# A change to a kernel

A Trainium2 kernel in raw Bass. Each change is traced through the code before it is run; then its result is given, and at the end why.

## The inputs

From the reference program:

~~~python
kernel_name = 'mk_perceiver_d4_seqx_r8_11f6d2'
~~~

The reference program's inputs, by name, type and shape:

~~~text
x: float32 [64, 32, 128]
ctx_1024: float32 [64, 257, 128]
mask_1xSxS2_ff0: float32 [1, 32, 257]
mask_BxS2_ik0: int32 [64, 257]
L0_xattn_kernel_q: float32 [1, 1, 128, 128]
L0_xattn_kernel_k: float32 [1, 1, 128, 128]
L0_xattn_kernel_v: float32 [1, 1, 128, 128]
L0_xattn_bias_q: float32 [128]
L0_xattn_bias_k: float32 [128]
L0_xattn_bias_v: float32 [128]
L0_attn_Wqkv: float32 [128, 384]
L0_attn_Wproj: float32 [128, 128]
L0_attn_cascade_w: float32 [15]
L0_ffn_centroids: float32 [8, 128]
L0_ffn_ln_g: float32 [8, 128]
L0_ffn_ln_b: float32 [8, 128]
L0_ffn_w1: float32 [8, 512, 128]
L0_ffn_b1: float32 [8, 512]
L0_ffn_w2: float32 [8, 128, 512]
L0_ffn_b2: float32 [8, 128]
L1_xattn_Wq: float32 [128, 1024]
L1_xattn_bq: float32 [1024]
L1_xattn_Wk: float32 [128, 1024]
L1_xattn_bk: float32 [1024]
L1_xattn_Wv: float32 [128, 1024]
L1_xattn_bv: float32 [1024]
L1_xattn_Wo: float32 [1024, 128]
L1_xattn_bo: float32 [128]
L1_attn_Wq: float32 [1024, 128]
L1_attn_Wk: float32 [1024, 128]
L1_attn_Wv: float32 [1024, 128]
L1_attn_Wa: float32 [1024, 128]
L1_attn_ba: float32 [1024]
L1_attn_Wb: float32 [16, 128]
L1_attn_bb: float32 [16]
L1_attn_Wg: float32 [16, 128]
L1_attn_bg: float32 [16]
L1_attn_WaR: float32 [1024, 128]
L1_attn_baR: float32 [1024]
L1_attn_Wo: float32 [128, 1024]
L1_attn_ln_w: float32 [128]
L1_attn_ln_b: float32 [128]
L1_ffn_weight: float32 [128, 128]
L1_ffn_bias: float32 [128]
L2_xattn_q_w: float32 [128, 128]
L2_xattn_q_b: float32 [128]
L2_xattn_k_w: float32 [128, 128]
L2_xattn_k_b: float32 [128]
L2_xattn_v_w: float32 [128, 128]
L2_xattn_v_b: float32 [128]
L2_attn_wq: float32 [128, 16, 64]
L2_attn_bq: float32 [16, 64]
L2_attn_wk: float32 [128, 16, 64]
L2_attn_bk: float32 [16, 64]
L2_attn_wv: float32 [128, 16, 64]
L2_attn_bv: float32 [16, 64]
L2_attn_wo: float32 [16, 64, 128]
L2_attn_bo: float32 [128]
L2_ffn_gate_w: float32 [16, 128]
L2_ffn_Wg: float32 [16, 512, 128]
L2_ffn_Wu: float32 [16, 512, 128]
L2_ffn_Wd: float32 [16, 128, 512]
L2_ffn_Sg: float32 [256, 128]
L2_ffn_Su: float32 [256, 128]
L2_ffn_Sd: float32 [128, 256]
L3_xattn_Wq: float32 [128, 128]
L3_xattn_bq: float32 [128]
L3_xattn_Aq: float32 [16, 128]
L3_xattn_Bq: float32 [128, 16]
L3_xattn_Wf: float32 [256, 128]
L3_xattn_bf: float32 [256]
L3_xattn_Af: float32 [16, 128]
L3_xattn_Bf: float32 [256, 16]
L3_xattn_Wp: float32 [128, 128]
L3_xattn_bp: float32 [128]
L3_xattn_Ap: float32 [16, 128]
L3_xattn_Bp: float32 [128, 16]
L3_attn_Wq: float32 [128, 128]
L3_attn_Wk: float32 [128, 128]
L3_attn_Wv: float32 [128, 128]
L3_attn_Wo: float32 [128, 128]
L3_ffn_Ws: float32 [8, 128]
L3_ffn_bs: float32 [8]
L3_ffn_W1: float32 [8, 128, 128]
L3_ffn_b1: float32 [8, 128]
L3_ffn_W2: float32 [8, 128, 128]
L3_ffn_b2: float32 [8, 128]
~~~

## The kernel

This version passes the check below. Parts that the changes do not touch are left out, as marked.

~~~python
from contextlib import ExitStack
import concourse.bass as bass
import numpy as np
from concourse import mybir
PHASES = (0, 1, 2, 3, 4, 5, 6, 7, 8, 9, 10, 11)
F32 = mybir.dt.float32
BF16 = mybir.dt.bfloat16
I32 = mybir.dt.int32
ALU = mybir.AluOpType
ACT = mybir.ActivationFunctionType
AX = mybir.AxisListType
ds = bass.ds
B, T, D = 64, 32, 128
N = B * T
S2 = 257
KC, NKC = 86, 3
SP2 = KC * NKC
H = 16
CH = 512
NCH = N // CH
TB = 128 // T
GROUPS, STRIP = B // 4, 9
# ... lines 23 to 65 left out
    def __init__(self, eng, sem, i=0, per=0, base=0):
        self.eng, self.sem, self.i, self.per, self.base, self.n = eng, sem, i, per, base, 0
# ... lines 68 to 74 left out
class Core:
    def __init__(self, nc, ctx, arr, out):
        self.nc, self.ctx, self.arr, self.out = nc, ctx, arr, out
# ... lines 78 to 80 left out
        self.psum = ctx.enter_context(nc.psum_tensor("psum", [128, 8, 512], F32))
        self.ps = [self.psum[:, k, :] for k in range(8)]
        self.ln_calls, self.arrivals, self.stored = 0, None, False
    def sb(self, name, shape, dt=F32, ctx=None):
        return (ctx or self.ctx).enter_context(self.nc.sbuf_tensor(name, shape, dt))
    def sem(self, name):
        return self.nc.alloc_semaphore(name=name)
    def const(self, name, rows=128):
        o, w = CONST[name]
        return self.c[:rows, o:o + w]
# ... lines 91 to 101 left out
    def __init__(self, k, ph, weights=None, src=None, affine=None, base=0, bufs=None, behind=None, free=None, rows=False):
# ... lines 103 to 225 left out
def l0_xattn(k):
    nc, ph, nm = k.nc, ExitStack(), "l0x_"
    s = {n: k.sem(nm + n) for n in ("pad", "bias", "q_mm", "q", "kp_mm", "kp", "v_mm", "v0", "v", "sc_mm", "sc",
                                    "turned", "o_mm", "x")}
    ctx_in = [k.sem(nm + f"ctx{j}") for j in range(2)]
    groups, width, third = B // 4, STRIP * 32, STRIP // 3
    with ph:
# ... lines 233 to 236 left out
        mask = k.sb(nm + "mask", [128, S2], ctx=ph)
        q = k.sb(nm + "q", [128, N], ctx=ph)
        ctxT = k.sb(nm + "ctxT", [128, 2, 4, width], ctx=ph)
# ... lines 240 to 243 left out
        kp_ps, sc_ps, v_ps, o_ps = k.ps[0], k.ps[1], k.ps[2:4], k.ps[4:8]
# ... lines 245 to 260 left out
        def _(pe):
            norm.tensor(pe)
            def keys(g, c):
# ... lines 264 to 386 left out
def l0_attn(k):
    nc, ph = k.nc, ExitStack()
    s = {n: k.sem("l0a_" + n) for n in ("set", "group", "p_mm", "turn", "qk", "v_mm", "vd", "ks", "sc_mm", "kept", "step", "shift", "exp",
                                        "att", "mean_mm", "t_mm", "t", "o_mm", "o", "out_mm", "x")}
    with ph:
# ... lines 392 to 406 left out
        mean_ps, t_ps, o_ps = k.ps[4:6], k.ps[6], k.ps[7]
# ... lines 408 to 413 left out
        def _(pe):
# ... lines 415 to 447 left out
            def turn(h, x):
                pe.wait_ge(s["att"], h * 2 + x + 1)
                if h < H - 1:
                    nc.tensor.matmul(mean_ps[x][:, :half * T], k.const("meanT"),
                                     att[:, x, h % 2].rearrange("p n s -> p (n s)"), start=True, stop=True
                                     ).then_inc(s["mean_mm"], 1)
                if h * 2 + x > 0:
                    pe.wait_ge(s["t"], h * 2 + x)
                for j in range(2):
                    mm = nc.tensor.transpose(t_ps[:, j * 128:(j + 1) * 128],
                                             att[:, x, h % 2, 4 * j:4 * j + 4].rearrange("p n s -> p (n s)"),
                                             k.const("ident"))
                mm.then_inc(s["t_mm"], 1)
# ... lines 461 to 506 left out
        def _(act):
            norm.scalar(act)
            def keys(c):
# ... lines 510 to 557 left out
        def _(dve):
# ... lines 559 to 571 left out
                    nc.vector.tensor_tensor(v3(tmp[:, n]), v3(k.ps[at + 1][:]), sin, ALU.mult).then_inc(s["turn"], 1)
# ... lines 573 to 585 left out
            def second(h, x):
                dve.wait_ge(s["exp"], h * 2 + x + 1)
# ... lines 588 to 592 left out
            nc.vector.tensor_copy(eye[:], k.const("ident")).then_inc(s["set"], 1)
# ... lines 594 to 611 left out
def l3_xattn(k):
    nc, ph = k.nc, ExitStack()
    s = {n: k.sem("l3x_" + n) for n in ("fold_mm", "fold", "set", "p_mm", "q", "ks", "vd", "sc_mm", "shift", "exp", "step",
                                        "at", "o_mm", "o", "wide_mm", "wide", "bias_mm", "bias", "out_mm", "x")}
    scale, units = float((D // H) ** -0.5), 4 * NCH
    with ph:
# ... lines 618 to 626 left out
        wf, cols = k.sb("l3x_wf", [128, 3, D], ctx=ph), k.sb("l3x_cols", [128, 6], ctx=ph)
# ... lines 628 to 634 left out
        q_ps, k_ps, v_ps, o_ps = k.ps[4], k.ps[5], k.ps[6], k.ps[7]
# ... lines 636 to 740 left out
        def _(act):
            norm.scalar(act)
            def queries(c):
# ... lines 744 to 746 left out
                nc.scalar.activation(q[:, c % 2, :], q_ps[:], ACT.Identity, scale=scale, bias=cols[:, 4:5]).then_inc(s["q"], 1)
            def keys(c):
# ... lines 749 to 764 left out
            def power(u):
                act.wait_ge(s["shift"], u + 1)
                nc.scalar.activation(a[:, u % 2, :], a[:, u % 2, :], ACT.Exp).then_inc(s["exp"], 1)
            def own(c):
# ... lines 769 to 771 left out
                nc.scalar.copy(o[:].rearrange("p g n -> p (g n)"), o_ps[:]).then_inc(s["o"], 1)
# ... lines 773 to 789 left out
        def _(dve):
# ... lines 791 to 799 left out
            def soften(u):
                dve.wait_ge(s["exp"], u + 1)
# ... lines 802 to 808 left out
            def add(c):
                dve.wait_ge(s["out_mm"], c + 1)
                x = k.X[:, c * CH:(c + 1) * CH]
                nc.vector.scalar_tensor_tensor(x, out_ps[:], cols[:, 5:6], x, ALU.add, ALU.add).then_inc(s["x"], 1)
# ... lines 813 to 816 left out
            nc.vector.tensor_scalar(cols[:, 4:5], bcol[:, 0:1], scale, None, ALU.mult).then_inc(s["set"], 1)
            nc.vector.tensor_copy(eye[:], k.const("ident")).then_inc(s["set"], 1)
# ... lines 819 to 827 left out
            nc.vector.tensor_tensor(cols[:, 5:6], o_ps[:, :1], bcol[:, 2:3], ALU.add).then_inc(s["bias"], 1)
# ... lines 829 to 838 left out
def routed_experts(k, nm, e, f4, gated, last=False):
    nc, ph, cap = k.nc, ExitStack(), 256
# ... lines 841 to 858 left out
    with ph:
        sb = lambda n, shape, dt=F32: k.sb(nm + n, shape, dt, ctx=ph)
# ... lines 861 to 869 left out
        before, each, base = sb("before", [128, e, NT + 1]), sb("each", [128, e, NT]), sb("base", [128, e, NT])
# ... lines 871 to 904 left out
        def _(pe):
            norm.tensor(pe)
            def turn(j):
                pe.wait_ge(x_in[group_of(j)], 16)
                if j >= 2:
                    pe.wait_ge(s["xe"], j - 1)
                for i in range(halves):
                    mm = nc.tensor.transpose(k.ps[j % 2][:, i * 128:(i + 1) * 128], xin[:, j, i, :D], k.const("ident"))
                mm.then_inc(s["xt_mm"], 1)
# ... lines 914 to 986 left out
        def _(dve):
            norm.vector(dve)
            step = Steps(dve, s["steps"])
            vc, tt = nc.vector, nc.vector.tensor_tensor
# ... lines 991 to 1016 left out
            else:
                step(tt(p[:], logits, bs[:].unsqueeze(1).to_broadcast([128, NT, e]), ALU.add))
                step(vc.tensor_reduce(mx[:], p[:], AX.X, ALU.max))
                tt(p[:], p[:], bc(mx[:]), ALU.subtract).then_inc(s["pick0"], 1)
# ... lines 1021 to 1029 left out
            tt(hot[:], iota, bc(mx[:]), ALU.is_equal).then_inc(s["hot"], 1)
# ... lines 1031 to 1063 left out
            if gated:
# ... lines 1065 to 1070 left out
                tt(k.X[:], k.X[:], k.XN[:], ALU.add).then_inc(s["resid"], 1)
# ... lines 1072 to 1086 left out
            def results(j):
# ... lines 1088 to 1092 left out
                if gated:
                    tt(ys[:, j % 2], part, b2, ALU.add).then_inc(s["y0"], 1)
# ... lines 1095 to 1098 left out
                else:
                    tt(ys[:, j % 2], part, b2, ALU.add).then_inc(s["y"], halves)
# ... lines 1101 to 1105 left out
            for c in range(NCH):
                dve.wait_ge(s["turn_mm"], c + 1)
                x = k.X[:, c * CH:(c + 1) * CH]
                tt(x, x, k.ps[c][:], ALU.add).then_inc(s["x"], 1)
# ... lines 1110 to 1139 left out
def l2_ffn(k):
    nc, ph, e, cap = k.nc, ExitStack(), 16, N * 2 // 16
# ... lines 1142 to 1155 left out
    with ph:
        sb = lambda n, shape, dt=F32: k.sb("l2f_" + n, shape, dt, ctx=ph)
# ... lines 1158 to 1189 left out
        def _(sp):
            norm.sync(sp)
            for dst, name in ((gw[:], "l2f_gw"), (cc[:], "l2f_cc"), (js[:], "l2f_js")):
                sp.dma_start(dst, k.arr[name]).then_inc(s["in"], 16)
            sp.dma_start(ws[:], k.arr["l2f_s"].rearrange("o p c -> (o p) c")).then_inc(s["sh_in"], 16)
# ... lines 1195 to 1205 left out
            for ex in range(e):
                if ex >= nw:
                    sp.wait_ge(s["y_mm"], ex - nw + 1)
                sp.dma_start(w[:, ex % nw, :], k.arr["l2f_w"][ex]).then_inc(w_in[ex % nw], 16)
# ... lines 1210 to 1216 left out
        def _(pe):
# ... lines 1218 to 1254 left out
            def turn(ex):
                pe.wait_ge(got[ex % 3], (ex // 3 + 1) * 32)
                if ex * 5 >= 3:
                    pe.wait_ge(s["unit"], ex * 5 - 2)
                for j in range(halves):
                    mm = nc.tensor.transpose(unit_ps[ex * 5 % 3][:, j * 128:(j + 1) * 128], xg[:, ex % 3, j, :D],
                                             k.const("ident"))
                mm.then_inc(s["xt_mm"], 1)
# ... lines 1263 to 1305 left out
            nc.tensor.matmul(k.ps[1][:, 16:17], lower, qtot[:], start=False, stop=True).then_inc(s["v_mm"], 1)
# ... lines 1307 to 1340 left out
        def _(act):
# ... lines 1342 to 1350 left out
            def high(ex):
# ... lines 1352 to 1356 left out
                nc.scalar.copy(cbs[:, ex % 2, :], cb).then_inc(s["cbs"], 1)
# ... lines 1358 to 1367 left out
            for c in range(NCH):
                act.wait_ge(s["rep_mm"], c + 1)
                nc.scalar.copy(rep[:, c * CH:(c + 1) * CH], k.ps[(5 + c) % 8][:]).then_inc(s["rep"], 1)
            for c in range(NCH):
                if c == NCH - 1:
                    act.wait_ge(norm.s["late"], PER)
                nc.scalar.copy(xr[:, c * 4:(c + 1) * 4, :], norm.bufs[5][:, c]).then_inc(s["row"], 1)
# ... lines 1375 to 1388 left out
        def _(dve):
# ... lines 1390 to 1458 left out
            dve.wait_ge(s["v_mm"], 1)
# ... lines 1460 to 1522 left out
def l1_ffn(k):
    nc, ph = k.nc, ExitStack()
# ... lines 1525 to 1527 left out
    with ph:
        sb = lambda n, shape, dt=F32: k.sb("l1f_" + n, shape, dt, ctx=ph)
# ... lines 1530 to 1538 left out
        xqT_ps, out_ps, turn_ps = [b.bitcast(BF16) for b in k.ps[4:6]], k.ps[6:8], k.ps[0:4]
# ... lines 1540 to 1591 left out
        def _(act):
            norm.scalar(act)
            act.wait_ge(s["w_mm"], 1)
            nc.scalar.copy(wqT[:], xqT_ps[1][:, :D]).then_inc(s["wT"], 1)
            for c in range(NCH):
                act.wait_ge(s["xqT_mm"], c + 1)
                nc.scalar.copy(xqT[:, c], xqT_ps[c % 2][:, :CH]).then_inc(s["xqT"], 1)
# ... lines 1599 to 1638 left out
def l2_attn(k):
    nc, ph, hp, w2 = k.nc, ExitStack(), H // 2, 1024
    steps = NCH * hp
    s = {n: k.sem("l2a_" + n) for n in ("v_mm", "v", "p_mm", "neg", "exp", "relu", "phi", "a_mm", "a", "y_mm", "den", "rec",
                                        "quot", "turn_mm", "ones", "y", "o_mm", "x")}
    with ph:
        wq, wk, wv = (k.sb("l2a_" + n, [128, w2], ctx=ph) for n in ("wq", "wk", "wv"))
        wo = k.sb("l2a_wo", [128, hp, D], ctx=ph)
        bq, bk = k.sb("l2a_bq", [128, hp], ctx=ph), k.sb("l2a_bk", [128, hp], ctx=ph)
        bv, bo = k.sb("l2a_bv", [128, w2], ctx=ph), k.sb("l2a_bo", [128, 1], ctx=ph)
# ... lines 1649 to 1660 stand in the diff
        block = ph.enter_context(nc.Block())
        @block.sync
        def _(sp):
            norm.sync(sp)
        @block.tensor
        def _(pe):
            norm.tensor(pe)
            def project(g):
# ... lines 1669 to 1672 left out
                for j, w in enumerate((wq, wk)):
                    nc.tensor.matmul(p_ps[j][:], w[:, n * 128:(n + 1) * 128], k.XN[:, chunk(c)], start=True, stop=True
                                     ).then_inc(s["p_mm"], 1)
            def values(piece):
# ... lines 1677 to 1679 left out
                elif piece >= 8:
# ... lines 1681 to 1684 left out
                nc.tensor.matmul(bank_of(piece)[:], k.XN[:, c * CH + t * 128:c * CH + (t + 1) * 128],
                                 wv[:, n * 512:(n + 1) * 512], start=True, stop=True).then_inc(s["v_mm"], 1)
            def weights_of(g):
                pe.wait_ge(s["phi"], 2 * g + 2)
# ... lines 1689 to 1713 stand in the diff
                if g > 0:
                    pe.wait_ge(s["y"], g)
                if piece_of(g + 3) is not None:
                    pe.wait_ge(s["v"], piece_of(g + 3) + 1)
                for t in range(4):
                    mm = nc.tensor.transpose(turn_ps[:, t * 128:(t + 1) * 128],
                                             quot[:, g % 2, t].rearrange("p h d -> p (h d)"), k.const("ident"))
                mm.then_inc(s["turn_mm"], 1)
            def out(g):
# ... lines 1723 to 1726 left out
                mm = nc.tensor.matmul(o_ps[:], wo[:, n, :], y[:, g % 2, :], start=(n == 0), stop=(n == hp - 1))
# ... lines 1728 to 1749 left out
        def _(act):
            norm.scalar(act)
            for g in range(steps + 3):
                if g < steps:
                    for j, bias in enumerate((bq, bk)):
# ... lines 1755 to 1759 left out
                        nc.scalar.activation(ex[:, g % 2, j, :], neg[:, g % 2, j, :], ACT.Exp).then_inc(s["exp"], 1)
                if g >= 3:
                    act.wait_ge(s["turn_mm"], g - 2)
                    nc.scalar.copy(y[:, (g - 3) % 2, :], turn_ps[:]).then_inc(s["y"], 1)
        @block.gpsimd
        def _(pool):
            norm.loaded(pool)
            for g in range(steps):
                for j in range(2):
                    pool.wait_ge(s["exp"], 2 * g + j + 1)
                    pool.wait_ge(s["relu"], 2 * g + j + 1)
                    if g >= 2:
                        pool.wait_ge(s["a_mm"], g - 1)
                    nc.gpsimd.tensor_tensor(phi[:, g % 2, j, :], pos[:, g % 2, j, :], ex[:, g % 2, j, :], ALU.add
                                            ).then_inc(s["phi"], 1)
        @block.vector
# ... lines 1776 to 1782 stand in the diff
                for j, bias in enumerate((bq, bk)):
                    dve.wait_ge(s["p_mm"], 2 * g + j + 1)
                    if g >= 2:
                        dve.wait_ge(s["exp"], 2 * (g - 2) + j + 1)
                    nc.vector.tensor_scalar(neg[:, g % 2, j, :], p_ps[j][:], bias[:, g % hp:g % hp + 1], 0.0, ALU.add, ALU.min
                                            ).then_inc(s["neg"], 1)
            def take_values(piece):
                c, t, n = piece // 8, piece % 8 // 2, piece % 2
                dve.wait_ge(s["v_mm"], piece + 1)
                if c >= 2:
# ... lines 1793 to 1805 stand in the diff
                    nc.vector.tensor_scalar(rden[:, 4 * i:4 * i + 4], nd[i][:, :, 64], 1e-6, None, ALU.add
                                            ).then_inc(s["den"], 1)
                dve.wait_ge(s["den"], 2 * g + 2)
                nc.vector.reciprocal(rden[:], rden[:]).then_inc(s["rec"], 1)
                dve.wait_ge(s["rec"], g + 1)
                for i in range(2):
                    tt(quot[:, g % 2, 2 * i:2 * i + 2].rearrange("p t h d -> p (t h) d"), nd[i][:, :, :64],
                       rden[:, 4 * i:4 * i + 4].unsqueeze(2).to_broadcast([128, 4, 64]), ALU.mult).then_inc(s["quot"], 1)
            def result(c):
                dve.wait_ge(s["o_mm"], c + 1)
                x = k.X[:, chunk(c)]
                nc.vector.scalar_tensor_tensor(out=x, in0=o_ps[:], scalar=bo[:], in1=x, op0=ALU.add, op1=ALU.add
# ... lines 1818 to 1823 left out
            for g in range(1, steps + 4):
                if g < steps:
                    split(g)
# ... lines 1827 to 1833 stand in the diff
                    result((g - 11) // hp)
def l3_attn(k):
    nc, ph = k.nc, ExitStack()
    s = {n: k.sem("l3a_" + n) for n in ("p_mm", "neg", "exp", "phi", "v", "kv_mm", "sum_mm", "kv", "y_mm", "rec", "y", "yt_mm",
                                        "yt", "o_mm", "x")}
    wide = D + H
    with ph:
        w = k.sb("l3a_w", [128, 4, D], ctx=ph)
        neg = k.sb("l3a_neg", [128, 2, CH], ctx=ph)
        phi = k.sb("l3a_phi", [128, 2, 2, CH], ctx=ph)
# ... lines 1844 to 1848 left out
        q_ps, k_ps, v_ps, turn_ps, kv_ps, y_ps = k.ps[0], k.ps[1], k.ps[2], k.ps[3], k.ps[4:8], k.ps[4:6]
# ... lines 1850 to 1854 left out
        def _(pe):
            norm.tensor(pe)
            def queries(c):
                if c > 0:
                    pe.wait_ge(s["phi"], c * 2)
# ... lines 1860 to 1869 left out
            def states(c):
                pe.wait_ge(s["phi"], c * 2 + 2)
# ... lines 1872 to 1897 left out
            def out(c):
# ... lines 1899 to 1904 left out
                nc.tensor.matmul(turn_ps[:], w[:, 3, :], yt[:], start=True, stop=True).then_inc(s["o_mm"], 1)
# ... lines 1906 to 1918 left out
        def _(act):
            norm.scalar(act)
            def front(c):
                for j in range(2):
                    act.wait_ge(s["neg"], c * 2 + j + 1)
                    nc.scalar.activation(neg[:, j, :], neg[:, j, :], ACT.Exp).then_inc(s["exp"], 1)
# ... lines 1925 to 1927 left out
                nc.scalar.copy(v[:].rearrange("p t d -> p (t d)"), v_ps[:]).then_inc(s["v"], 1)
            front(0)
            for c in range(NCH):
# ... lines 1931 to 1935 left out
                nc.scalar.copy(yt[:], turn_ps[:]).then_inc(s["yt"], 1)
        @block.vector
        def _(dve):
            norm.vector(dve)
            blk = k.const("blk8").unsqueeze(1).to_broadcast([128, 4, D])
# ... lines 1941 to 1945 left out
            def features(c):
                for j, bank in enumerate((q_ps, k_ps)):
                    dve.wait_ge(s["exp"], c * 2 + j + 1)
                    nc.vector.scalar_tensor_tensor(phi[:, c % 2, j, :], bank[:], 0.0, neg[:, j, :], ALU.max, ALU.add
                                                   ).then_inc(s["phi"], 1)
# ... lines 1951 to 1959 left out
            def divide(c):
                for j in range(2):
# ... lines 1962 to 1967 left out
                    nc.vector.tensor_tensor(y[:, 2 * j:2 * j + 2, :].rearrange("p t (h e) -> p t h e", h=H),
                                            x[:, :, :D].rearrange("p t (h e) -> p t h e", h=H),
                                            r.unsqueeze(3).to_broadcast([128, 2, H, D // H]), ALU.mult).then_inc(s["y"], 1)
            low(0)
            features(0)
            for c in range(NCH):
# ... lines 1974 to 1981 left out
                nc.vector.tensor_tensor(x, x, turn_ps[:], ALU.add).then_inc(s["x"], 1)
            dve.wait_ge(s["x"], NCH)
def l1_xattn(k):
    nc, ph, hp = k.nc, ExitStack(), H // 2
# ... lines 1986 to 2036 left out
def strip_attention(k, nm, wqk, bqk, wvo, bo, ph):
    nc = k.nc
    s = {n: k.sem(nm + n) for n in ("q_mm", "qx", "s_mm", "mx", "exp", "rec", "norm", "pt", "u_mm", "u", "o_mm", "x",
                                    "pad")}
    keys_in, vals_in = ([k.sem(nm + f"{n}{j}") for j in range(2)] for n in ("keys_in", "vals_in"))
    keys = k.sb(nm + "keys", [128, 2, 4, SP2], ctx=ph)
    vals = k.sb(nm + "vals", [128, 2, STRIP, D], ctx=ph)
# ... lines 2044 to 2049 left out
    cols = lambda g: slice(g * 128, g * 128 + 128)
    weigh_at, project_at = (2, 3, 4, 6, 7, 8, 10, 11, 12), (5, 9, 13, 15)
    with nc.Block() as block:
        @block.sync
        def _(sp):
            for g in range(GROUPS):
                if g >= 2:
                    sp.wait_ge(s["s_mm"], 16 * (g - 1))
                sp.dma_start(keys[:, g % 2].rearrange("p c m -> p (c m)"),
                             k.arr["ctxT"][:, g * 4 * SP2:(g + 1) * 4 * SP2]).then_inc(keys_in[g % 2], 16)
# ... lines 2060 to 2064 left out
        def _(pe):
# ... lines 2066 to 2076 left out
            def score(g, n):
# ... lines 2078 to 2082 left out
                if t >= 3:
                    pe.wait_ge(s["exp"], t - 2)
# ... lines 2085 to 2087 left out
                mm.then_inc(s["s_mm"], 1)
            def weigh(g, j):
                if j == 0:
                    pe.wait_ge(s["pt"], 16 * g + 16)
                    pe.wait_ge(vals_in[g % 2], (g // 2 + 1) * 16)
                    if g > 0:
                        pe.wait_ge(s["u"], 4 * g)
                for c in range(4):
                    r = slice(32 * c, 32 * c + 32)
                    mm = nc.tensor.matmul(u_ps[c][:], vals[r, g % 2, j, :], pt[r, g % 2, :, j, :], start=(j == 0),
                                          stop=(j == STRIP - 1))
                if j == STRIP - 1:
                    mm.then_inc(s["u_mm"], 1)
# ... lines 2101 to 2123 left out
        def _(act):
            def exp(g, n):
                t = 16 * g + n
                act.wait_ge(s["mx"], t + 1)
                if t >= 4:
                    act.wait_ge(s["pt"], t - 3)
                nc.scalar.activation(p[:, t % 4, :S2], s_ps[t % 3][:, :S2], ACT.Exp, bias=col[:, 0, t % 4:t % 4 + 1],
                                     accum_out=col[:, 1, t % 4:t % 4 + 1]).then_inc(s["exp"], 1)
            def take_u(g, c):
# ... lines 2133 to 2136 left out
                nc.scalar.copy(ub[:, c].rearrange("p h q -> p (h q)"), u_ps[c][:]).then_inc(s["u"], 1)
# ... lines 2138 to 2147 left out
        def _(dve):
            def take_queries(g, r):
                dve.wait_ge(s["q_mm"], 4 * g + r + 1)
                if g >= 2:
                    dve.wait_ge(s["s_mm"], 16 * (g - 2) + 4 * r + 4)
# ... lines 2153 to 2155 left out
            def maximum(t):
                dve.wait_ge(s["s_mm"], t + 1)
                nc.vector.tensor_reduce(col[:, 0, t % 4:t % 4 + 1], s_ps[t % 3][:, :S2], AX.X, ALU.max, negate=True
                                        ).then_inc(s["mx"], 1)
            def inverse(t):
                dve.wait_ge(s["exp"], t + 1)
                nc.vector.reciprocal(col[:, 2, t % 4:t % 4 + 1], col[:, 1, t % 4:t % 4 + 1]).then_inc(s["rec"], 1)
            def turn(t):
                g, n = divmod(t, 16)
                dve.wait_ge(s["norm"], t + 1)
                if n == 0 and g >= 2:
                    dve.wait_ge(s["u_mm"], g - 1)
                nc.vector.transpose(pt[:, g % 2, n].rearrange("p j r -> p (j r)"), p[:, t % 4, :]).then_inc(s["pt"], 1)
# ... lines 2169 to 2194 left out
                nc.gpsimd.tensor_scalar(p[:, t % 4, :S2], p[:, t % 4, :S2], col[:, 2, t % 4:t % 4 + 1], None, ALU.mult
                                        ).then_inc(s["norm"], 1)
def l2_xattn(k):
    nc, ph, nm = k.nc, ExitStack(), "l2x_"
# ... lines 2199 to 2205 stand in the diff
        w, b = k.sb("l2x_w", [128, 3, D], ctx=ph), k.sb("l2x_b", [128, 3], ctx=ph)
        q = k.sb("l2x_q", [128, N], ctx=ph)
# ... lines 2208 to 2214 stand in the diff
        pt = k.sb(nm + "pt", [KC, 2, NKC, H * T], ctx=ph)
        top, sums, rec = (k.sb(nm + n, [128, 2, 4], ctx=ph) for n in ("top", "sums", "rec"))
        lane = k.sb(nm + "lane", [128, 2, 4, T], ctx=ph)
        own, o, t = k.sb(nm + "own", [128, 2, 4, T], ctx=ph), k.sb(nm + "o", [128, 2, T], ctx=ph), k.sb(nm + "t", [128, 2, T], ctx=ph)
        s_ps, t_ps, k_ps, u_ps = k.ps[0:4], k.ps[4:6], k.ps[6], k.ps[7]
# ... lines 2220 to 2222 left out
        def since(eng, sem, i, n):
            if type(i) is int:
                if i * 2 + n > 0:
                    eng.wait_ge(sem, i * 2 + n)
            else:
                eng.wait_ge(sem, i * 2 + n)
# ... lines 2229 to 2240 left out
        def turns_of(eng, body):
            for l in range(2):
                body(0, l, True, True)
            with eng.Fori(1, turns - 1) as i:
                for l in range(2):
                    body(i, l, True, True)
            for l in range(2):
                body(turns - 1, l, l == 0, False)
        @block.sync
        def _(sp):
            norm.sync(sp)
            sp.dma_start(w[:], k.arr["l2x_w"]).then_inc(s["w"], 16)
            sp.dma_start(b[:], k.arr["l2x_b"]).then_inc(s["w"], 16)
# ... lines 2254 to 2260 stand in the diff
            for l in range(2):
                sp.dma_start(mask[0:128:32, l, :], table[:, l * SP2:(l + 1) * SP2].to_broadcast([4, SP2])
# ... lines 2263 to 2272 stand in the diff
                since(pool, s["s_mm"], i * 2, l * 2 - 2) if type(i) is int else pool.wait_ge(s["s_mm"], i * 4 + (l * 2 - 2))
                nc.gpsimd.tensor_tensor(qx[:, l], q[:, ds((i * 2 + l) * T, T)].unsqueeze(1).to_broadcast([128, 4, T]),
                                        k.const("hmask4").unsqueeze(2).to_broadcast([128, 4, T]), ALU.mult
                                        ).then_inc(s["qx"], 1)
            def lanes(i, l):
                since(pool, s["rec"], i, l + 1)
                since(pool, s["u_mm"], i, l - 1)
                nc.gpsimd.tensor_tensor(lane[:, l % 2], rec[:, l % 2].unsqueeze(2).to_broadcast([128, 4, T]),
                                        delta.unsqueeze(1).to_broadcast([128, 4, T]), ALU.mult).then_inc(s["lane"], 1)
            pool.wait_ge(s["q"], NCH)
# ... lines 2283 to 2304 stand in the diff
                sl = l % 2
                since(pe, s["qx"], i, l + 1)
                since(pe, s["keys"], i, l + 1)
                pe.wait_ge(mask_in[sl], (i + l // 2) * 16 + 16)
                each(pe, s["exp"], i, 4 * l)
                for j in range(4):
                    r = slice(32 * j, 32 * j + 32)
                    nc.tensor.matmul(s_ps[j][:, :S2], qx[r, sl].rearrange("p h q -> p (h q)"), keys[r, sl, :S2], start=True,
                                     stop=False)
                for j in range(4):
                    r = slice(32 * j, 32 * j + 1)
                    mm = nc.tensor.matmul(s_ps[j][:, :S2], one[r, :], mask[r, sl, :S2], start=False, stop=True)
                    if j % 2 == 1:
                        mm.then_inc(s["s_mm"], 1)
            def turn(i, l, j):
                each(pe, s["exp"], i, 4 * l + j + 1)
                twice(pe, s["pt0" if j % 2 == 0 else "pt1"], i, 2 * l + j // 2)
                for c in range(NKC):
                    mm = nc.tensor.transpose(t_ps[j % 2][:KC, c * 128:(c + 1) * 128], p[:, l, j, c * KC:(c + 1) * KC],
                                             k.const("ident"))
                mm.then_inc(s["t_mm"], 1)
            def weigh(i, l):
                sl = l % 2
                twice(pe, s["pt0"], i, 2 * l + 2)
                twice(pe, s["pt1"], i, 2 * l + 2)
                since(pe, s["vals"], i, l + 1)
                since(pe, s["lane"], i, l + 1)
                since(pe, s["o"], i, l)
                for c in range(NKC):
                    for f in range(4):
                        nc.tensor.matmul(u_ps[32 * f:32 * f + 32, :128], vals[:, sl, c, 32 * f:32 * f + 32],
                                         pt[:, sl, c, 128 * f:128 * f + 128], start=(c == 0), stop=(c == NKC - 1))
                for f in range(4):
                    mm = nc.tensor.matmul(u_ps[32 * f:32 * f + 32, 128:128 + T], mine, lane[:, sl, f, :], start=True,
                                          stop=True)
                mm.then_inc(s["u_mm"], 1)
# ... lines 2341 to 2347 left out
            pe.wait_ge(s["keys"], 1)
            make_keys(0, 1)
            score(0, 0)
# ... lines 2351 to 2368 stand in the diff
            turns_of(pe, body)
            weigh(turns - 1, 1)
        def take_turned(eng, copy, i, l, j):
            each(eng, s["t_mm"], i, 4 * l + j + 1)
            if j < 2:
                since(eng, s["u_mm"], i, l - 1)
            copy(pt[:, l, :, j * 128:(j + 1) * 128],
                 t_ps[j % 2][:KC, :NKC * 128].rearrange("p (c r) -> p c r", c=NKC)
                 ).then_inc(s["pt0" if j % 2 == 0 else "pt1"], 1)
        @block.scalar
        def _(act):
            norm.scalar(act)
            def take_keys(i, l):
                since(act, s["k_mm"], i, l + 1)
                twice(act, s["s_mm"], i, 2 * l - 2)
                nc.scalar.activation(keys[:, l % 2, :], k_ps[:, :SP2], ACT.Identity, bias=b[:, 1:2]).then_inc(s["keys"], 1)
            def take_values(i, l):
                since(act, s["v_mm"], i, l + 1)
                since(act, s["u_mm"], i, l - 1)
                nc.scalar.copy(vals[:, l % 2].rearrange("p c d -> p (c d)"), k_ps[:KC, :NKC * D]).then_inc(s["vals"], 1)
            def exp(i, l, j):
                twice(act, s["mx"], i, 2 * l + j // 2 + 1)
                each(act, s["t_mm"], i, 4 * l + j - 7)
                if j == 0:
                    since(act, s["rec"], i, l - 1)
                nc.scalar.activation(p[:, l % 2, j, :S2], s_ps[j][:, :S2], ACT.Exp, bias=top[:, l % 2, j:j + 1],
                                     accum_out=sums[:, l % 2, j:j + 1]).then_inc(s["exp"], 1)
            act.wait_ge(s["pad"], 1)
            take_keys(0, 0)
            take_keys(0, 1)
            for j in range(4):
# ... lines 2400 to 2415 stand in the diff
        @block.vector
        def _(dve):
            norm.vector(dve)
# ... lines 2419 to 2425 left out
            nc.vector.tensor_scalar(mask_b[:], mask_i[:], 0.0, NEG, ALU.is_gt, ALU.mult).then_inc(s["mask"], 1)
            def maxima(i, l, pair):
                twice(dve, s["s_mm"], i, 2 * l + pair + 1)
# ... lines 2429 to 2434 left out
            def results(i, l):
                g, sl = i * 2 + l, l % 2
                since(dve, s["u_mm"], i, l + 1)
                nc.vector.tensor_tensor(own[:, sl], u_ps[:, :128].rearrange("p (h q) -> p h q", h=4),
                                        k.const("hmask4").unsqueeze(2).to_broadcast([128, 4, T]), ALU.mult
                                        ).then_inc(s["own"], 1)
                since(dve, s["own"], i, l + 1)
                nc.vector.tensor_reduce(o[:, sl, :], own[:, sl].rearrange("p h q -> p q h"), AX.X, ALU.add
                                        ).then_inc(s["sum"], 1)
                since(dve, s["sum"], i, l + 1)
                nc.vector.tensor_tensor(t[:, sl, :], o[:, sl, :], u_ps[:, 128:128 + T], ALU.mult).then_inc(s["o"], 1)
                since(dve, s["o"], i, l + 1)
                x = k.X[:, ds(g * T, T)]
                nc.vector.scalar_tensor_tensor(out=x, in0=t[:, sl, :], scalar=b[:, 2:3], in1=x, op0=ALU.add, op1=ALU.add
                                               ).then_inc(s["x"], 1)
            maxima(0, 0, 0)
# ... lines 2451 to 2465 stand in the diff
def l1_attn(k):
    nc, ph, hp, pairs = k.nc, ExitStack(), H // 2, 2
    slot = lambda h: hp * (h % 2) + h // 2
    names = ("src", "srcv", "k_mm", "k", "q_mm", "q", "gate_mm", "gate", "nb_mm", "nb", "small", "bc_mm", "kn", "v_mm", "v",
             "rowS", "rowR", "mS_mm", "mS", "mR_mm", "mR", "kc", "back", "wideM", "wideX", "y_mm", "y", "z_mm", "t", "u_mm",
             "u", "p_mm", "r", "y2_mm", "y2", "z2_mm", "t2", "wr_mm", "wr", "o_mm", "o", "out_mm", "x", "zero", "diag",
             "norm", "turn", "steps", "resid", "colr", "kr")
    s = {n: k.sem("l1d_" + n) for n in names}
    with ph:
        sb = lambda n, shape, dt=F32: k.sb("l1d_" + n, shape, dt, ctx=ph)
# ... lines 2476 to 2495 left out
        cols = sb("cols", [128, 3, 1024])
# ... lines 2497 to 2508 left out
        bank = lambda n: (4, 6)["AB".index(n)]
# ... lines 2510 to 2531 left out
        def _(act):
# ... lines 2533 to 2535 left out
            copy, activation = nc.scalar.copy, nc.scalar.activation
            def take(i, mm, dst, n, done):
                for j in range(2):
                    act.wait_ge(s[mm], i * 2 + j + 1)
                    copy(dst[:, j * 512:(j + 1) * 512], k.ps[bank(n) + j][:]).then_inc(s[done], 1)
            def source(i):
                if i > 0:
                    act.wait_ge(s["nb_mm"], i)
                copy(src[:], k.XN[:, i * 128:(i + 1) * 128]).then_inc(s["src"], 1)
            def take_k(i):
# ... lines 2546 to 2548 left out
                for j in range(2):
                    act.wait_ge(s["k_mm"], i * 2 + j + 1)
                    copy(flat(kk, j), k.ps[bank("A") + j][:])
                    activation(flat(ksq, j), k.ps[bank("A") + j][:], ACT.Square).then_inc(s["k"], 1)
            def take_q(i):
# ... lines 2554 to 2556 left out
                for j in range(2):
# ... lines 2558 to 2561 left out
                    copy(y[:, :, 1, :, 1], x[:, :, :, 1]).then_inc(s["q"], 1)
# ... lines 2563 to 2582 left out
            def gather(i):
# ... lines 2584 to 2589 left out
                copy(at[:, H:, :], mr[:, i % 2, :, 1, :]).then_inc(s["kc"], 1)
# ... lines 2591 to 2609 left out
            def source_v(i):
                if i > 0:
                    act.wait_ge(s["v_mm"], i * 2)
                copy(srcv[:], k.XN[:, i * 128:(i + 1) * 128]).then_inc(s["srcv"], 1)
            def move_r(i):
# ... lines 2615 to 2617 left out
                copy(cols[:, 2], cols[:, 1]).then_inc(s["colr"], 1)
# ... lines 2619 to 2677 left out
        def _(pe):
# ... lines 2679 to 2780 left out
            def values(i):
# ... lines 2782 to 2786 left out
                for j in range(2):
                    nc.tensor.matmul(k.ps[bank("A") + j][:], srcv[:], wv[:, j * 512:(j + 1) * 512], start=True, stop=True
                                     ).then_inc(s["v_mm"], 1)
# ... lines 2790 to 2921 left out
        def _(dve):
            first.vector(dve)
            norm.vector(dve)
            tt, vc = nc.vector.tensor_tensor, nc.vector
# ... lines 2926 to 2933 left out
            def keys(i):
# ... lines 2935 to 2949 left out
            def begin(i, gate, f_k, f_q, done):
# ... lines 2951 to 2956 left out
                tt(odd(rw[:, f_q]), odd(rw[:, 4]), odd(gate[:]), ALU.mult).then_inc(s[done], 1)
# ... lines 2958 to 2981 left out
            def mask(lv, f):
                m = 1 << lv
                return lmask[:, lv].rearrange("p (n m) -> p n m", m=m).unsqueeze(1).to_broadcast([128, hp * f, 16 // m, m])
# ... lines 2985 to 3051 left out
            def turn(i):
                dve.wait_ge(s["kc"], i + 1)
                t = Steps(dve, s["turn"], i, 2)
                first = lambda x: x[:, T:T * T:2 * (T + 1)]
                t(vc.transpose(lt[:, :T * T], kc[:]))
                t(vc.tensor_scalar(first(xi), first(lt), -1.0, None, ALU.mult))
# ... lines 3058 to 3095 left out
            def result(i):
                dve.wait_ge(s["out_mm"], i + 1)
                x = k.X[:, i * 128:(i + 1) * 128]
                tt(x, x, out_ps(i)[:, :128], ALU.add).then_inc(s["x"], 1)
# ... lines 3100 to 3166 left out
    ctx = ExitStack()
# ... lines 3168 to 3177 left out
def laid_out(a):
    f = lambda v: np.ascontiguousarray(v)
    ctx = a["ctx_1024"]
# ... lines 3181 to 3224 left out
    lanes = np.arange(128, dtype=np.float32)[:, None]
# ... lines 3226 to 3260 left out
    rows, cols = np.arange(128)[:, None], np.arange(T)[None]
# ... lines 3262 to 3298 left out
def kernel(**inputs):
# ... lines 3300 to 3303 left out
    arr = {n: nc.dram_tensor("in_" + n, v.shape, mybir.dt.from_np(v.dtype), kind="ExternalInput").ap()
# ... lines 3305 to 3309 left out
~~~

## The check

Each version is built for the chip and then run in the instruction-level simulator with its race detector on. The run must end, and the outputs must be finite and agree with the reference within bounds. A version can fail by a data race, a semaphore race, a deadlock, NaN or inf, wrong values, a read of memory that it has not written, or a refusal by the build. The simulator fills memory that was never written with NaN and refuses most reads of bytes that still belong to an earlier tile.

## Change 1, to the kernel above

~~~diff
--- before.py
+++ after.py
@@ -1649,12 +1649,13 @@
         v = k.sb("l2a_v", [128, 2, 4, H, 65], ctx=ph)
         quot, rden = k.sb("l2a_quot", [128, 2, 4, 2, 64], ctx=ph), k.sb("l2a_rden", [128, 8], ctx=ph)
         neg, ex, pos, phi = (k.sb("l2a_" + n, [128, 2, 2, CH], ctx=ph) for n in ("neg", "ex", "pos", "phi"))
-        a = k.sb("l2a_a", [128, 2, 2, CH], ctx=ph)
+        a = k.sb("l2a_a", [128, 2, 2, 4, T], ctx=ph)
         y = k.sb("l2a_y", [128, 2, CH], ctx=ph)
         weights = loads(k, "l2a_", ((wq[:], "l2a_wq"), (wk[:], "l2a_wk"), (wv[:], "l2a_wv"), (wo[:], "l2a_wo"),
                                          (bq[:], "l2a_bq"), (bk[:], "l2a_bk"), (bv[:], "l2a_bv"), (bo[:], "l2a_bo")))
         norm = Norm(k, ph, weights, base=4)
-        p_ps, a_ps, nd_ps, o_ps, turn_ps = k.ps[0:2], k.ps[2:4], k.ps[4:6], k.ps[6], k.ps[7]
+        p_ps, a_ps, nd_ps, o_ps, turn_ps = k.ps[0:2], k.psum[:, 2:4, :4 * T], k.ps[4:6], k.ps[6], k.ps[7]
+        strip = lambda b: slice(b * T, b * T + T)
         chunk = lambda c: slice(c * CH, (c + 1) * CH)
         piece_of = lambda g: g + 6 if g >= 2 and g + 6 < steps else None
         bank_of = lambda piece: k.ps[2 + piece % 4] if piece < 8 else turn_ps
@@ -1689,25 +1690,26 @@
                 if g == 0:
                     pe.wait_ge(s["v"], 8)
                 else:
-                    pe.wait_ge(s["a"], 2 * g)
-                for h in range(2):
-                    r = slice(h * 64, h * 64 + 64)
-                    for t in range(4):
-                        cols = slice(t * 128, t * 128 + 128)
-                        mm = nc.tensor.matmul(a_ps[h][:, cols], phi[r, g % 2, 1, cols], phi[r, g % 2, 0, cols], start=True,
-                                              stop=True)
+                    pe.wait_ge(s["a"], g)
+                for t in range(4):
+                    for b in range(4):
+                        for h in range(2):
+                            r, cols = slice(h * 64, h * 64 + 64), strip(4 * t + b)
+                            mm = nc.tensor.matmul(a_ps[strip(b), h, strip(t)], phi[r, g % 2, 1, cols], phi[r, g % 2, 0, cols],
+                                                  start=True, stop=True)
                 mm.then_inc(s["a_mm"], 1)
             def read(g):
                 c, n = divmod(g, hp)
-                pe.wait_ge(s["a"], 2 * g + 2)
+                pe.wait_ge(s["a"], g + 1)
                 pe.wait_ge(s["v"], 8 * c + 8)
                 if g > 0:
                     pe.wait_ge(s["quot"], 2 * g)
                 for t in range(4):
                     for h in range(2):
-                        mm = nc.tensor.matmul(nd_ps[t // 2][:, (t % 2 * 2 + h) * 65:(t % 2 * 2 + h + 1) * 65],
-                                              a[:, g % 2, h, t * 128:t * 128 + 128], v[:, c % 2, t, 2 * n + h, :],
-                                              start=True, stop=True)
+                        for b in range(4):
+                            mm = nc.tensor.matmul(nd_ps[t // 2][strip(b), (t % 2 * 2 + h) * 65:(t % 2 * 2 + h + 1) * 65],
+                                                  a[strip(b), g % 2, h, t, :], v[strip(b), c % 2, t, 2 * n + h, :],
+                                                  start=True, stop=True)
                 mm.then_inc(s["y_mm"], 1)
             def turn(g):
                 pe.wait_ge(s["quot"], 2 * g + 2)
@@ -1776,7 +1778,6 @@
         def _(dve):
             norm.vector(dve)
             tt = nc.vector.tensor_tensor
-            blk = k.const("blk32").unsqueeze(1).to_broadcast([128, 4, 128])
             heads = lambda x: x.rearrange("p (h d) -> p h d", d=64)
             nd = [b[:, :260].rearrange("p (x d) -> p x d", d=65) for b in nd_ps]
             def split(g):
@@ -1793,13 +1794,11 @@
                     dve.wait_ge(s["y_mm"], hp * (c - 1))
                 tt(v[:, c % 2, t, 8 * n:8 * n + 8, :64], heads(bank_of(piece)[:]), heads(bv[:, n * 512:(n + 1) * 512]), ALU.add
                    ).then_inc(s["v"], 1)
-            def mask(g):
+            def take_weights(g):
                 dve.wait_ge(s["a_mm"], g + 1)
                 if g >= 2:
                     dve.wait_ge(s["y_mm"], g - 1)
-                for h in range(2):
-                    tt(a[:, g % 2, h, :].rearrange("p (t l) -> p t l", t=4), a_ps[h][:].rearrange("p (t l) -> p t l", t=4), blk,
-                       ALU.mult).then_inc(s["a"], 1)
+                nc.vector.tensor_copy(a[:, g % 2].rearrange("p h t q -> p h (t q)"), a_ps).then_inc(s["a"], 1)
             def quotient(g):
                 dve.wait_ge(s["y_mm"], g + 1)
                 for i in range(2):
@@ -1827,7 +1826,7 @@
                 if piece_of(g) is not None:
                     take_values(piece_of(g))
                 if g <= steps:
-                    mask(g - 1)
+                    take_weights(g - 1)
                 if 2 <= g < steps + 2:
                     quotient(g - 2)
                 if g >= 11 and (g - 11) % hp == 0:
@@ -2199,7 +2198,7 @@
     names = ("w", "q_mm", "q", "qx", "k_mm", "v_mm", "keys", "vals", "mask", "table", "s_mm", "mx", "exp", "rec", "lane",
              "t_mm", "pt0", "pt1", "u_mm", "own", "sum", "o", "x", "pad")
     s = {n: k.sem(nm + n) for n in names}
-    ctx_in, mask_in = ([k.sem(nm + f"{n}{j}") for j in range(2)] for n in ("ctx_in", "mask_in"))
+    key_in, val_in, mask_in = ([k.sem(nm + f"{n}{j}") for j in range(2)] for n in ("key_in", "val_in", "mask_in"))
     table = nc.dram_tensor("l2x_table", (1, B * SP2), BF16, kind="Internal").ap()
     turns = B // 2
     with ph:
@@ -2208,7 +2207,7 @@
         one, pick = k.sb("l2x_one", [128, 128], BF16, ctx=ph), k.sb("l2x_pick", [128, 2 * T], ctx=ph)
         mask_i, mask_b = k.sb("l2x_mask_i", [B, SP2], I32, ctx=ph), k.sb("l2x_mask_b", [B, SP2], BF16, ctx=ph)
         mask = k.sb("l2x_mask", [128, 2, SP2], BF16, ctx=ph)
-        ctxT, keys = (k.sb(nm + n, [128, 2, SP2], ctx=ph) for n in ("ctxT", "keys"))
+        ctxK, ctxV, keys = (k.sb(nm + n, [128, 2, SP2], ctx=ph) for n in ("ctxK", "ctxV", "keys"))
         vals = k.sb(nm + "vals", [KC, 2, NKC, D], ctx=ph)
         qx = k.sb(nm + "qx", [128, 2, 4, T], ctx=ph)
         p = k.sb(nm + "p", [128, 2, 4, SP2], ctx=ph)
@@ -2254,7 +2253,8 @@
             sp.dma_start(pick[:], k.arr["l2x_pick"]).then_inc(s["w"], 16)
             sp.dma_start(mask_i[:], k.arr["ctx_mask"]).then_inc(s["w"], 16)
             for l in range(2):
-                sp.dma_start(ctxT[:, l, :], k.arr["ctxT"][:, l * SP2:(l + 1) * SP2]).then_inc(ctx_in[l], 16)
+                sp.dma_start(ctxK[:, l, :], k.arr["ctxT"][:, l * SP2:(l + 1) * SP2]).then_inc(key_in[l], 16)
+                sp.dma_start(ctxV[:, l, :], k.arr["ctxT"][:, l * SP2:(l + 1) * SP2]).then_inc(val_in[l], 16)
             sp.wait_ge(s["mask"], 1)
             sp.dma_start(table.rearrange("o (b m) -> (o b) m", b=B), mask_b[:]).then_inc(s["table"], 16)
             sp.wait_ge(s["table"], 16)
@@ -2263,10 +2263,13 @@
                              ).then_inc(mask_in[l], 16)
             with sp.Fori(1, turns) as i:
                 for l in range(2):
-                    sp.wait_ge(s["v_mm"], i * 2 + (l - 1))
-                    sp.dma_start(ctxT[:, l, :], k.arr["ctxT"][:, ds(i * (2 * SP2) + l * SP2, SP2)]).then_inc(ctx_in[l], 16)
+                    sp.wait_ge(s["k_mm"], i * 2 + (l - 1))
+                    sp.dma_start(ctxK[:, l, :], k.arr["ctxT"][:, ds(i * (2 * SP2) + l * SP2, SP2)]).then_inc(key_in[l], 16)
+                    sp.wait_ge(s["s_mm"], i * 4 + (2 * l - 2))
                     sp.dma_start(mask[0:128:32, l, :], table[:, ds(i * (2 * SP2) + l * SP2, SP2)].to_broadcast([4, SP2])
                                  ).then_inc(mask_in[l], 16)
+                    sp.wait_ge(s["v_mm"], i * 2 + (l - 1))
+                    sp.dma_start(ctxV[:, l, :], k.arr["ctxT"][:, ds(i * (2 * SP2) + l * SP2, SP2)]).then_inc(val_in[l], 16)
         @block.gpsimd
         def _(pool):
             def spread(i, l):
@@ -2283,22 +2286,23 @@
             spread(0, 0)
             spread(0, 1)
             lanes(0, 0)
-            lanes(0, 1)
             with pool.Fori(1, turns) as i:
                 for l in range(2):
                     spread(i, l)
-                for l in range(2):
-                    lanes(i, l)
+                    lanes(i, l - 1)
+            lanes(turns - 1, 1)
         @block.tensor
         def _(pe):
             norm.tensor(pe)
             def make_keys(i, l):
                 sl = l % 2
-                pe.wait_ge(ctx_in[sl], (i + l // 2) * 16 + 16)
-                nc.tensor.matmul(k_ps[:, :SP2], w[:, 1, :], ctxT[:, sl, :], start=True, stop=True).then_inc(s["k_mm"], 1)
+                pe.wait_ge(key_in[sl], (i + l // 2) * 16 + 16)
+                since(pe, s["vals"], i, l - 1)
+                nc.tensor.matmul(k_ps[:, :SP2], w[:, 1, :], ctxK[:, sl, :], start=True, stop=True).then_inc(s["k_mm"], 1)
             def make_values(i, l):
+                pe.wait_ge(val_in[l % 2], (i + l // 2) * 16 + 16)
                 for c in range(NKC):
-                    mm = nc.tensor.matmul(k_ps[:KC, c * D:(c + 1) * D], ctxT[:, l % 2, c * KC:(c + 1) * KC], w[:, 2, :],
+                    mm = nc.tensor.matmul(k_ps[:KC, c * D:(c + 1) * D], ctxV[:, l % 2, c * KC:(c + 1) * KC], w[:, 2, :],
                                           start=True, stop=True)
                 mm.then_inc(s["v_mm"], 1)
             def score(i, l):
@@ -2351,18 +2355,19 @@
             pe.wait_ge(s["keys"], 2)
             make_values(0, 0)
             def body(i, l, one_more, two_more):
+                turn(i, l, 0)
                 if one_more:
                     score(i, l + 1)
-                if type(i) is not int or i * 2 + l > 0:
-                    weigh(i, l - 1)
-                turn(i, l, 0)
-                since(pe, s["vals"], i, l + 1)
                 if two_more:
                     make_keys(i, l + 2)
                 turn(i, l, 1)
+                if type(i) is not int or i * 2 + l > 0:
+                    weigh(i, l - 1)
                 turn(i, l, 2)
                 if two_more:
                     since(pe, s["keys"], i, l + 3)
+                elif one_more:
+                    since(pe, s["vals"], i, l + 1)
                 if one_more:
                     make_values(i, l + 1)
                 turn(i, l, 3)
@@ -2400,16 +2405,13 @@
                 exp(0, 0, j)
             take_values(0, 0)
             def body(i, l, one_more, two_more):
-                if one_more:
-                    exp(i, l + 1, 0)
-                    exp(i, l + 1, 1)
-                take_turned(act, nc.scalar.copy, i, l, 0)
                 if two_more:
                     take_keys(i, l + 2)
+                take_turned(act, nc.scalar.copy, i, l, 1)
                 if one_more:
-                    exp(i, l + 1, 2)
-                    exp(i, l + 1, 3)
-                take_turned(act, nc.scalar.copy, i, l, 2)
+                    for j in range(4):
+                        exp(i, l + 1, j)
+                take_turned(act, nc.scalar.copy, i, l, 3)
                 if one_more:
                     take_values(i, l + 1)
             turns_of(act, body)
@@ -2451,15 +2453,15 @@
             maxima(0, 0, 1)
             inverse(0, 0)
             def body(i, l, one_more, two_more):
+                take_turned(dve, nc.vector.tensor_copy, i, l, 0)
                 if one_more:
                     maxima(i, l + 1, 0)
                     maxima(i, l + 1, 1)
+                take_turned(dve, nc.vector.tensor_copy, i, l, 2)
                 if type(i) is not int or i * 2 + l > 0:
                     results(i, l - 1)
-                take_turned(dve, nc.vector.tensor_copy, i, l, 1)
                 if one_more:
                     inverse(i, l + 1)
-                take_turned(dve, nc.vector.tensor_copy, i, l, 3)
             turns_of(dve, body)
             results(turns - 1, 1)
 LEVELS = 5
~~~

### Trace

1. Hunks in order.
- l2_attn buffers: `a` goes from [128,2,2,512] to [128,2,2,4,32]; `a_ps` becomes `k.psum[:, 2:4, :128]`; `strip(b)` is new.
- l2_attn PE: `weights_of` issues 32 matmuls of K=64, M=32, N=32; `read` issues 32 matmuls of K=32, M=32, N=65; waits on `s["a"]` change from 2g, 2g+2 to g, g+1.
- l2_attn DVE: `blk` removed; `mask` becomes `take_weights`, with one increment per g.
- l2_xattn: `ctxT` is split into `ctxK` and `ctxV` with `key_in` and `val_in`; SP loop waits; pool `lanes` are rotated; the PE, ACT and DVE bodies are reordered; t_ps evacuation of even j moves to DVE and odd j to ACT.

2. l2_attn arithmetic. D per head pair is 128 rows, 64 per head; T=32, a chunk is 512 = 16 sequences, 4 per t. For t, b: `cols = strip(4*t+b)` selects sequence 4t+b. Output `a_ps[strip(b), h, strip(t)]` is partitions 32b..32b+31, bank 2+h, columns 32t..32t+31. Entry [key, query]. `read` uses lhsT `a[strip(b), g%2, h, t, :]` [32 keys, 32 queries] and rhs `v[strip(b), ...]` [32, 65], output partitions strip(b). This is exactly the diagonal block that `blk32` kept. Copy: `a[:, g%2]` is "p h t q -> p h (t q)" [128,2,128], matching `a_ps` [128,2,128].

3. Are the operands legal? phi rows start at 0 or 64, output at 0/32/64/96. K=32, row start 96 likewise matches an output column tile at 96. The skill's TensorE page puts tile positions at multiples of 32 from the operands' starts. For `weights_of`, K=64 row tiles 0 and 64 write different banks: h=0 to bank 2, h=1 to bank 3. Different row tiles of one tiling mode into one bank and quadrant at once is the forbidden case; h selects both row tile and bank, so no clash. For `read`, row tile b writes quadrant b of bank 4 + t//2: row tiles 0..3 concurrently in one bank, but different quadrants. The PSUM page says the collision is bank × quadrant, and that different quadrants run clean in its measurements for engine pairs; the tiling guide it quotes says row tiles may not access the same bank. The passing 32×32 form in the l2_xattn `weigh` is different (one row range, four columns). In `weigh` of strip_attention, `r = slice(32*c,...)` writes `u_ps[c]`, one bank per row tile. So row tiles sharing a bank in different quadrants is a residual question; the measured collision names "one bank × quadrant".

4. has_written: `start=True` on each. In `weights_of`, each start clears bits of bank × quadrant, but every matmul is a single-matmul group, so nothing accumulates. Data is not cleared. In `read` the same holds. Closed.

5. Waits on `s["a"]`. One increment per g from `take_weights(g)`. `weights_of(g)` waits `s["a"] >= g`, so copy g-1 finished before a_ps is overwritten. `read(g)` waits g+1. DVE `take_weights(g)` waits `a_mm >= g+1` and, for g>=2, `y_mm >= g-1`, so read(g-2) is done with slot g%2. Other waits on `s["a"]` could lie in the left-out PE lines 1669-1684 and 1723-1749. Values pieces below 8 use banks 2..5, and `pe.wait_ge(s["v"], 8)` guards g=0. Pieces from 8 use `turn_ps`, bank 7. Lines 1677-1684 would guard turn_ps against `s["y"]`; `a` is not needed for it. `a_ps` spans two banks in one DVE read; the skill's advanced page says trn2 allows reading several banks with one instruction. DVE source bank 2 and 3 against PE: weights_of(g+1) waits for it. GpSimd waits `a_mm` unchanged.

6. l2_xattn space. One more [128,2,257] fp32 buffer is 2,056 bytes per partition, and l2_attn shrinks. The total cannot be formed from the printed lines; growth is small.

7. SP loop. Sequence G = 2i+l. At i=1, l=0: wait `k_mm >= 1`: make_keys(0,0) done, ctxK[0] is free. Then `s_mm >= 2`. `score` increments `s_mm` twice per G (j=1 and j=3), so score(0,0) gives 2: mask[0] free. Bound i*4+2l-2 = 2(G-1), with the mask slot last used by G-2, whose finish is 2(G-1). Correct. `v_mm >= 1`: make_values(0,0). For G the bound is G-1. Correct.
SP order is blocking: ctxK(G), mask(G), ctxV(G). Can PE need ctxK(G+1) before v_mm G-1? make_keys(G+1) is issued in body(G-1), and needs SP to have passed wait v_mm >= G-1, i.e. make_values(G-2). That is issued in body(G-3). Fine. mask(G) is needed at score(G), body(G-1), and waits for score(G-2), fine. ctxV(G) at make_values(G) in body(G-1), waits make_values(G-2), fine. ctxK(G+2) needs in body(G): SP wait v_mm >= G for ctxV(G+1), i.e. make_values(G-1), issued in body(G-2). Fine.

8. Semaphores key_in[sl]: `(i + l//2)*16+16`; for l=2, (i+1)*16+16. Each slot's next DMA is gated on a matmul that waited the previous count, so no two are in flight. Order SP observes only k_mm, and k_mm comes after the PE's wait on key_in. Closed. val_in is likewise behind v_mm. mask_in: gated by s_mm, after the PE wait `mask_in`. Closed.

9. PE prologue: `keys>=1`, make_keys(0,1), score(0,0), `keys>=2`, make_values(0,0). New in make_keys: `since(pe, s["vals"], i, l-1)`. For make_keys(0,1): i*2+n = 0, skipped. make_keys(0,0) in left-out lines 2341-2347: n=-1, skipped. For make_keys(0,2): n=1, waits vals>=1: values(0,0) taken out of k_ps (bank 6). Right. General: make_keys(G+2) waits vals >= G+1, values(G) taken. Right bank hand-over: make_values(G) → take_values(G) → make_keys(G+2) → take_keys → `keys >= G+3` → make_values(G+1). For the last turn, body(31,0): one_more, not two_more; `vals >= i*2+l+1 = 63`: values(62) taken before make_values(63). Good; `two_more` is True for l of body(30,·): make_keys(62),(63). Good.

10. PE body against ACT and DVE, G=0. PE: turn(0,0): waits exp>=1; pt0 >= 0 ("twice" body is unseen; called with 2l + j//2 = 0). Transposes to t_ps[0]. score(1): waits exp >= 4 (4l=4), qx>=2, keys>=2. make_keys(2): vals>=1. turn 1: exp>=2, pt1>=0. weigh skipped. turn 2: pt0 >= 1. make_values(1): keys>=3. turn 3: pt1 >= 1.
ACT: exp(0,·) ×4, take_values(0), body0: take_keys(2): waits k_mm>=3, `s_mm` twice 2l-2 = 2 (score(0) done with keys[0]). take_turned j=1: t_mm>=2. exp(1,0..3): needs mx 3,4; `t_mm >= 4l+j-7` = -3.. with l=1: skipped. take_turned 3: t_mm>=4. take_values(1): v_mm>=2.
DVE: maxima(0,·), inverse(0), body0: take_turned 0 (t_mm>=1); maxima(1,0),(1,1) (s_mm 3,4); take_turned 2 (t_mm>=3); inverse(1).
No cycle: PE turn 2 needs pt0>=1 from DVE's first step; make_values(1) needs keys>=3 from ACT's first step; turn 3 needs pt1>=1, ACT's second. 

11. G=1 (body(0,1)). PE: turn(0): exp>=5, pt0>=2 (DVE take 2 of G=0). score(2): exp >= 8: exp(1,·) on ACT body0, fine. make_keys(3): vals>=2, ACT end of body0, needing v_mm>=2, given. turn 1; weigh(0): pt0>=2, pt1>=2, vals>=1, lane>=1, `o`>=0. turn 2: pt0>=3 — DVE take_turned(G=1,j=0): since j<2, waits u_mm >= i*2+l-1 = 0, skipped. For G=2: u_mm >= 1: weigh(0), issued in PE body(1). Does slot pt[G%2] free: G=2 uses pt[0], read by weigh(0). Good. j>=2 follows on the same engine in order: j=0→2 on DVE, j=1→3 on ACT. Each parity's own engine waited. Good.
ACT body(1): take_keys(3): k_mm>=4, s_mm >= 2l-2... l=3 gives 4, score(1). take_turned 1: t_mm>=6. exp(2,j): t_mm >= 4·2+j-7 = 1+j: turn(0,j) finished with p[0]; rec >= 1 at j=0. Good.
DVE body(1): take 0; maxima(2) needs s_mm 5,6; take 2 needs t_mm>=7, PE turn 2 after weigh(0), which needs lane>=1 from pool. results(0): u_mm>=1. inverse(2): exp of G=2.

12. The slot of t_ps: turn j uses t_ps[j%2]; wait on pt0 for j even counts 2l+j//2, previous evacuations of the bank. Bank 4 read by DVE, bank 5 by ACT: consistent with the semaphore names, single incrementer each. pt0 and pt1 parity unchanged; pt0 formerly ACT, now DVE, still one engine per semaphore.

13. Results and `o`: weigh(G) waits `o >= G` (results(G-1) read u_ps). results(G-1) runs on DVE in body(G), after take 2; weigh(G) issued in PE body(G+1) after turn 1. DVE body(G) take 2 needs PE turn 2 in body(G), after weigh(G-1). weigh(G-1) needs `o >= G-1`, results(G-2) in DVE body(G-1). Fine. results(G-1) reads u_ps after `t` op increments `o`; the printed reads all precede `o`. Also take_turned(G+1, j=0) waits u_mm >= G: weigh(G-1) in body(G). Fine.

14. Pool: prologue spread(0), spread(1), lanes(0); loop: spread(i,l), lanes(i,l-1). i=1,l=0: spread(2) waits s_mm >= 4+0-2 = 2; lanes(1,-1) is G=1: `l % 2` = 1, slot right; rec>=2, u_mm: i*2+l-1 = 0: `since` with register i gives `i*2 + (-2)` = 0, satisfied trivially. l=1: spread(3) waits s_mm>=4; lanes(1,0): G=2, rec>=3, u_mm>=1. Last: lanes(31,1) G=63. All 64 covered once. Deadlock: weigh(1) in PE body(2) needs lane 2, which follows spread(2), s_mm 2: fine. score(G+1) needs qx G+2; spread(G+1) follows lanes(G-1), needing rec>=G and u_mm>=G-2. inverse(G-1) is in DVE body(G-2). u_mm G-2 is weigh(G-3), body(G-2). Fine.

15. Is `rec` slot reuse covered? inverse(G+1) in body(G) rewrites rec[(G+1)%2], read by lanes(G-1). The DVE previously ran results(G-1) before inverse(G+1), which waits u_mm >= G, hence weigh(G-1), hence lane >= G. It still does, in this order: results, then inverse. For body(0): inverse(1) writes the fresh slot. `sums`/`top`: exp(G+1) overwrites sums slot of G-1 and waits rec >= G. maxima(G+1) overwrites top[(G+1)%2], read by exp(G-1); s_mm for G+1 follows score(G+1)'s wait exp >= 4(G+1), so exp(G-1) is done. Good.

16. `vals` and bank 6: take_values(G) waits u_mm >= G-1 with l: since(u_mm, i, l-1), called with l+1: u_mm >= G for values G+1. weigh(G-1) in PE body(G) before make_values(G+1). Good. keys: take_keys(G+2) needs s_mm>=2G+2, score(G), prior. make_keys(3)'s k_ps is written only after vals. For make_keys(0,1) in the prologue it waits keys>=1. Good. Final: PE weigh(31,1) needs pt 128 and lane 64; DVE's results(63) follows. In the last turn body(31,1): turn 3 alone, one_more False, no vals wait; weigh(63) waits vals>=64, satisfied by ACT body(31,0).

17. Bank sharing across engines: u_ps bank 7 is DVE-read under `u_mm`, k_ps bank 6 is ACT only, s_ps banks 0..3 read by ACT exp and DVE maxima: exp waits mx of its pair, covering banks 2p and 2p+1, so the DVE reads of those banks are over. score waits all exp. Good.

18. Weighing. Every changed wait closes. The riskiest new access is `read` in l2_attn, four K=32 row tiles writing one bank in four quadrants; the measured collision is per bank × quadrant, and `strip(b)` on both sides gives each row tile its own quadrant. `weigh` and `lanes` after rotation close on `since(pe, s["lane"], i, l + 1)` and the `results` wait on `u_mm`. The forecast is a pass, with the unseen left-out waits on `s["a"]` as residual risk.

Verdict before the run: it passes the check (chance of passing: 82 in 100).

### Result

The version passed the check.

## Why change 1 passed

A near version failed with a data race:

~~~text
PsumBankConflict: PSUM bank conflict (core 0): PE WRITE(psum) and the earlier Activation READ(psum) both use PSUM bank 6, partitions 0-31, and nothing orders them: the earlier instruction is Activation instruction #2277 and engine PE is only synchronized with Activation instructions through #2276.
Prior Instruction I-34758 : ACT TensorCopy wait:S[l2x_u_mm]>=R[Activation_tmp_34735] out=[dt.float32@l2x_vals_set:[[768, 86], [1, 384]]] in=[dt.float32@psum_set+3072:[[4096, 86], [1, 384]]]  update:S[l2x_vals]++1
[cut]
~~~

From that version to this one:

~~~diff
--- before.py
+++ after.py
@@ -2365,6 +2365,9 @@
                     weigh(i, l - 1)
                 turn(i, l, 2)
+                if two_more:
+                    since(pe, s["keys"], i, l + 3)
+                elif one_more:
+                    since(pe, s["vals"], i, l + 1)
                 if one_more:
-                    since(pe, s["keys"], i, l + 3 if two_more else l + 2)
                     make_values(i, l + 1)
                 turn(i, l, 3)
~~~

The weakest place is `k_ps`, PSUM bank 6, which alternates between keys and values: PE writes it and ACT reads it. In most turns PE waits `since(pe, s["keys"], i, l + 3)` before `make_values(i, l + 1)`. That covers the last ACT reads, because `make_keys(i, l + 2)` itself waits for `vals`.

In `body(turns - 1, 0)` there is no `make_keys`, so the last reader is `take_values` of G=62. There `elif one_more: since(pe, s["vals"], i, l + 1)` waits for 31·2+1 = 63, so that copy has finished before `make_values` of G=63 writes.

The near version waited `keys` at `l + 2` there, 64, which the key copies had already met and which says nothing of the value copy. Its message fits: the prior instruction is the ACT TensorCopy that updates `l2x_vals`, reading `psum_set+3072`, 86 partitions by 384 columns, and PE is synchronized with Activation only through #2276, one short. Its register wait places it in the loop, likely the last trip writing slot 0 of `vals`; the PE instruction is likely `make_values` of G=63.

The rule comes from the message and the PSUM page: two engines on one bank and quadrant need an order.

The trace in hindsight. The forecast was right. Step 9 decided it: it follows the bank from values to keys and computes `vals >= i*2+l+1 = 63` for the last turn, the wait the near version lacked.

Step 16 is false in "turn 3 alone": `body(31,1)` runs all four turns and `weigh(62)`; only `score`, `make_keys` and `make_values` drop out. Step 3 is false in "The passing 32×32 form": the `vals` operand in `weigh` has KC = 86 rows, by 32 columns. Step 6 is false in its size: `SP2` is 86·3 = 258, so the added buffer is [128,2,258], 2,064 bytes per partition. Step 13 is false in "reads u_ps after `t` op increments `o`": that op is itself the last read of `u_ps`, as the step's next clause says.

Steps 5 and 9 lean on left-out lines. The run settles that the checker accepts the `s["a"]` waits. Step 3's doubt, four row tiles in separate quadrants of one bank, is settled for the checker only; the chip was not run.

To carry over. When two producers share one PSUM bank and a loop's last turn drops one of them, check that the wait before the remaining write counts the copy that last read the bank in that turn, not one met earlier.
